# A change to a kernel

A Trainium2 kernel in Tile for eight cores. Each change is traced through the code before it is run; then its result is given, and at the end why.

## The inputs

From the reference program:

~~~python
kernel_name = 'mk_flamingo_gated_d1_seqx_r4_2eb7bf'
~~~

The reference program's inputs, by name, type and shape, before any split over the cores:

~~~text
x: bfloat16 [16, 256, 512]
ctx_2048: bfloat16 [16, 256, 512]
g_xattn: bfloat16 [1]
g_ffn: bfloat16 [1]
L0_xattn_Wq: bfloat16 [512, 2048]
L0_xattn_Wk: bfloat16 [512, 2048]
L0_xattn_Wv: bfloat16 [512, 2048]
L0_xattn_Wo: bfloat16 [2048, 512]
L0_ffn_w_gate: bfloat16 [2048, 512]
L0_ffn_w_up: bfloat16 [2048, 512]
L0_ffn_w_down: bfloat16 [512, 2048]
L0_ffn_ln_weight: bfloat16 [2048]
~~~

## The kernel

This version passes the check below.

~~~python
import numpy as np
import concourse.bass as bass
import concourse.tile as tile
from concourse import mybir
from concourse.replica_groups import get_cc_xor_peer_info
F32 = mybir.dt.float32
BF16 = mybir.dt.bfloat16
ACT = mybir.ActivationFunctionType
ALU = mybir.AluOpType
AX = mybir.AxisListType
CORES = ("core_a", "core_b", "hbm")
GROUPS = [list(range(8))]
MAGIC = 12582912.0
LN_EPS = 1e-5
Q_EPS = 1e-5
RMS_EPS = 1e-6
P = 128
D = 512
COLS = [[(0, 512)], [(0, 512)], [(0, 256), (256, 512)], [(0, 256), (256, 512)]]
KT = 4
H = 16
HG = 4
NG = 4
NT = 4
I = 2048
NB = 3
Q0 = 1
FILL = [(0, 0, 2), (0, 2, 4), (0, 4, 7), (1, 0, 5)]
R_LO = 1e-10
R_HI = 1e10
SCALE = 1.0 / float(np.sqrt(128.0))
LAT = 0.15
PE, DVE, POOL, ACTE = mybir.EngineType.PE, mybir.EngineType.DVE, mybir.EngineType.Pool, mybir.EngineType.Activation
class Op:
    def __init__(self, name, opts, deps, bufs, emit):
        self.name, self.opts, self.deps, self.bufs, self.emit = name, opts, deps, bufs, emit
        self.start = self.end = self.eng = None
        self.lst = 0.0
        self.succ = []
def plan(ops, sequence, caps, held):
    by = {o.name: o for o in ops}
    for o in ops:
        for d in o.deps:
            by[d].succ.append(o)
    t, due = 0.0, {}
    for n in sequence:
        due[n] = t
        t += by[n].opts[0][1]
        if n[0] == "D" and n[-1] == "3":
            due["st" + n[1:3]] = t + 0.5
    order, seen = [], set()
    def visit(o):
        if o.name not in seen:
            seen.add(o.name)
            for n in o.succ:
                visit(n)
            order.append(o)
    for o in ops:
        visit(o)
    users = {}
    for o in order:
        o.lst = min([due.get(o.name, t + 2.0)] + [n.lst - LAT - o.opts[0][1] for n in o.succ])
        for b in o.bufs:
            users.setdefault(b, []).append(o)
    ring, taken, out = {}, set(held), []
    for b in held:
        ring.setdefault(b[0], []).append(b)
    busy = {}
    todo = sorted(ops, key=lambda o: o.lst)
    def ready(o):
        before = [by[d] for d in o.deps]
        for b in o.bufs:
            r = ring.setdefault(b[0], [])
            if b not in taken and len(r) >= caps[b[0]]:
                before += users[r[-caps[b[0]]]]
        if any(p.start is None for p in before):
            return None
        return max([p.end + LAT for p in before], default=0.0)
    while todo:
        cand = {}
        for o in todo:
            at = ready(o)
            if at is not None:
                for e, d in o.opts:
                    begin = max(at, busy.get(e, 0.0))
                    cand.setdefault(e, []).append((begin, o.lst, begin + d, o, e))
        best = []
        for l in cand.values():
            soon = min(c[0] for c in l) + 0.05
            best.append(min((c for c in l if c[0] <= soon), key=lambda c: c[1]))
        o_begin, _, o_end, o, e = min(best, key=lambda c: (round(c[0], 6), c[2]))
        o.start, o.end, o.eng = o_begin, o_end, e
        busy[e] = o_end
        for b in o.bufs:
            if b not in taken:
                taken.add(b)
                ring[b[0]].append(b)
        todo.remove(o)
        out.append(o)
    return out
def input_shard_spec():
    return {
        "x": (CORES, None, None),
        "ctx_2048": (CORES, None, None),
        "L0_ffn_w_gate": (CORES, None),
        "L0_ffn_w_up": (CORES, None),
        "L0_ffn_w_down": (None, CORES),
    }
def kernel(tc, ins, outs):
    nc = tc.nc
    out = outs[0]
    from contextlib import ExitStack
    with ExitStack() as es:
        es.enter_context(nc.allow_low_precision(reason="bf16 matmul operands"))
        es.enter_context(nc.allow_non_contiguous_dma(reason="weight layouts"))
        pool = lambda name, bufs=1, **k: es.enter_context(tc.tile_pool(name=name, bufs=bufs, **k))
        cst = pool("cst")
        act = pool("act")
        wts = pool("wts")
        sml = pool("sml", bufs=4)
        bwrk = pool("bwrk", bufs=3)
        es_a = ExitStack()
        pool_a = lambda name, bufs=1, **k: es_a.enter_context(tc.tile_pool(name=name, bufs=bufs, **k))
        aact = pool_a("aact")
        awts = pool_a("awts", bufs=2)
        qkv = pool_a("qkv", bufs=2)
        wrk = pool_a("wrk", bufs=2)
        ps = pool("ps", bufs=2, space=bass.MemoryType.PSUM)
        ctx_n = aact.tile([P, NT, D], BF16, name="ctx_n")
        ctx_src = ins["ctx_2048"][:, :, :].rearrange("b (s p) d -> p (b s) d", p=P)
        for t in range(NT):
            nc.sync.dma_start(out=ctx_n[:, t, :], in_=ctx_src[:, t, :])
        x_n = act.tile([P, NT, D], BF16, name="x_n")
        ident = cst.tile([P, P], BF16, name="ident")
        nc.gpsimd.memset(ident[:], 1.0)
        nc.gpsimd.affine_select(out=ident[:], in_=ident[:], pattern=[[-1, P]], compare_op=ALU.is_equal, fill=0.0, base=0, channel_multiplier=1)
        wq, wk, wv = [], [], []
        def load_w(lst, key, g, eng):
            t = awts.tile([P, KT, 512], BF16, name=f"{key}_{g}", tag=key)
            eng.dma_start(out=t[:], in_=ins[key][:, g * 512:(g + 1) * 512].rearrange("(k p) n -> p k n", p=P))
            lst.append(t)
        wk.append(awts.tile([P, KT, 512], BF16, name="L0_xattn_Wk_0", tag="L0_xattn_Wk"))
        for j in range(2):
            nc.sync.dma_start(out=wk[0][:, :, j * 256:(j + 1) * 256], in_=ins["L0_xattn_Wk"][:, j * 256:(j + 1) * 256].rearrange("(k p) n -> p k n", p=P))
        x_src = ins["x"][:, :, :].rearrange("b (s p) d -> p (b s) d", p=P)
        for b in range(2):
            nc.sync.dma_start(out=x_n[:, 2 * b:2 * b + 2, :], in_=x_src[:, 2 * b:2 * b + 2, :])
        load_w(wv, "L0_xattn_Wv", 0, nc.sync)
        load_w(wq, "L0_xattn_Wq", 0, nc.sync)
        gb = cst.tile([P, 2], BF16, name="gb")
        nc.sync.dma_start(out=gb[:, 0:1], in_=ins["g_xattn"][:].partition_broadcast(P))
        nc.sync.dma_start(out=gb[:, 1:2], in_=ins["g_ffn"][:].partition_broadcast(P))
        wg_s = wrk.tile([P, 3, 1024], BF16, name="w_shard", bufs=1)
        nc.sync.dma_start(out=wg_s[:, 0, :].rearrange("p (a h) -> p a h", a=2), in_=ins["L0_ffn_w_gate"][:, :].rearrange("(a p) h -> p a h", p=P))
        nc.sync.dma_start(out=wg_s[:, 1, :].rearrange("p (a h) -> p a h", a=2), in_=ins["L0_ffn_w_up"][:, :].rearrange("(a p) h -> p a h", p=P))
        nc.sync.dma_start(out=wg_s[:, 2, :].rearrange("p (a i) -> p a i", a=4), in_=ins["L0_ffn_w_down"][:, :].rearrange("(a p) i -> p a i", p=P))
        def load_group(g):
            load_w(wk, "L0_xattn_Wk", g, nc.sync)
            load_w(wq, "L0_xattn_Wq", g, nc.sync)
            load_w(wv, "L0_xattn_Wv", g, nc.sync)
        load_group(1)
        wo = wts.tile([P, H, D], BF16, name="wo")
        wo_src = ins["L0_xattn_Wo"][0:NB * 512, :].rearrange("(g h c a e) n -> g h a c (e n)", h=HG, c=2, a=32, e=2)
        for g in range(NB):
            for hh in range(HG):
                nc.sync.dma_start(out=wo[32 * hh:32 * hh + 32, 4 * g:4 * g + 4, :].rearrange("p (c e) n -> p c (e n)", e=2), in_=wo_src[g, hh])
        nc.sync.dma_start(out=wo[:, NB * 4:H, :], in_=ins["L0_xattn_Wo"][NB * 512:, :].rearrange("(k p) n -> p k n", p=P))
        lnw = cst.tile([P, I], BF16, name="lnw")
        nc.sync.dma_start(out=lnw[:], in_=ins["L0_ffn_ln_weight"][:].partition_broadcast(P))
        load_group(2)
        load_group(3)
        ones_b = cst.tile([P, 1], BF16, name="ones_b")
        nc.gpsimd.memset(ones_b[:], 1.0)
        ones_f = cst.tile([P, P], F32, name="ones_f")
        nc.gpsimd.memset(ones_f[:], 1.0)
        nhalf = cst.tile([P, 4], F32, name="nhalf")
        nc.gpsimd.memset(nhalf[:], -0.5)
        magic = cst.tile([P, 1], F32, name="magic")
        nc.gpsimd.memset(magic[:], MAGIC)
        tg = cst.tile([P, 2], F32, name="tg")
        def rsqrt(dst, var, eps, n):
            nc.gpsimd.tensor_scalar(dst, var, eps, None, op0=ALU.add)
            nc.gpsimd.tensor_tensor(out=dst, in0=dst, in1=nhalf[:, :n], op=ALU.pow)
        warm = cst.tile([P, 512], BF16, name="warm")
        nc.vector.memset(warm[:], 0.0)
        def warm_up(n):
            pw = ps.tile([P, 512], F32, name="sc", tag="sc")
            for _ in range(n):
                nc.tensor.matmul(pw[:], warm[:, 0:P], warm[:], start=True, stop=True)
        ctxT = act.tile([P, KT, 512], BF16, name="ctxT")
        xnT = act.tile([P, KT, 512], BF16, name="xnT")
        def transpose_rows(src, dst, t, eng=None, tag="tp"):
            pt = ps.tile([P, 1024], BF16, name=tag, tag=tag)
            for k in range(KT):
                nc.tensor.transpose(pt[:, k * P:(k + 1) * P], src[:, k * P:(k + 1) * P], ident[:])
            if eng is nc.scalar:
                nc.scalar.copy(dst[:, :, t * P:(t + 1) * P], pt[:, :512].rearrange("p (k n) -> p k n", k=KT))
            else:
                nc.vector.tensor_copy(dst[:, :, t * P:(t + 1) * P], pt[:, :512].rearrange("p (k n) -> p k n", k=KT))
        def proj_T(w, src, dst, hh, eng, tag="mm"):
            pm = ps.tile([P, 512], F32, name="mm", tag=tag)
            for k in range(KT):
                nc.tensor.matmul(pm[:], w[:, k, hh * P:(hh + 1) * P], src[:, k, :], start=(k == 0), stop=(k == KT - 1))
            if eng is nc.scalar:
                nc.scalar.copy(dst[:, hh, :], pm[:])
            else:
                nc.vector.tensor_copy(dst[:, hh, :], pm[:])
        def proj_V(w, dst, t, eng, tag="mm"):
            pm = ps.tile([P, 512], F32, name="mm", tag=tag)
            for k in range(KT):
                nc.tensor.matmul(pm[:], ctxT[:, k, t * P:(t + 1) * P], w[:, k, :], start=(k == 0), stop=(k == KT - 1))
            if eng is nc.scalar:
                nc.scalar.copy(dst[:, t, :, 0:P], pm[:].rearrange("p (h n) -> p h n", h=HG))
            else:
                nc.vector.tensor_copy(dst[:, t, :, 0:P], pm[:].rearrange("p (h n) -> p h n", h=HG))
        def group_tiles():
            kT = qkv.tile([P, HG, 512], BF16, name="kT")
            qT = qkv.tile([P, HG, 512], BF16, name="qT")
            vN = qkv.tile([P, NT, HG, 130], BF16, name="vN")
            nc.gpsimd.memset(vN[:, :, :, P:P + 2], 1.0)
            return kT, qT, vN
        cur = group_tiles()
        mv = sml.tile([P, NT, 2], F32, name="mv", bufs=1)
        rs1 = sml.tile([P, NT], F32, name="rs1", bufs=1)
        def ln1_stats(t):
            st = sml.tile([P, 6], F32, name="bnst")
            nc.vector.bn_stats(st[:], x_n[:, t, :])
            nc.vector.bn_aggr(mv[:, t, :], st[:])
        xns = []
        def ln1_apply(t):
            xn = wrk.tile([P, D], BF16, name="xn", bufs=NT)
            nc.vector.tensor_scalar(xn[:], x_n[:, t, :], mv[:, t, 0:1], rs1[:, t:t + 1], op0=ALU.subtract, op1=ALU.mult)
            xns.append(xn)
        in_order = tc.manual_schedule(engines={PE, DVE, ACTE, POOL})
        in_order.__enter__()
        exp_table = sml.tile([P, 1], F32, name="exp_table", bufs=1)
        nc.scalar.activation(exp_table[:], nhalf[:, 0:1], ACT.Exp)
        warm_up(4)
        for t in range(NT):
            transpose_rows(ctx_n[:, t, :], ctxT, t, nc.scalar if t % 2 else nc.vector, "av" if t > 1 else "tp")
        warm_up(2)
        for hh in range(HG):
            proj_T(wk[0], ctxT, cur[0], hh, nc.scalar)
        for b in range(2):
            for t in (2 * b, 2 * b + 1):
                ln1_stats(t)
            rsqrt(rs1[:, 2 * b:2 * b + 2], mv[:, 2 * b:2 * b + 2, 1], LN_EPS, 2)
            if b:
                for t in range(2):
                    ln1_apply(t)
        proj_V(wv[0], cur[2], 0, nc.scalar)
        for t in range(2, NT):
            ln1_apply(t)
        transpose_rows(xns[0][:], xnT, 0)
        proj_V(wv[0], cur[2], 1, nc.scalar)
        transpose_rows(xns[1][:], xnT, 1)
        proj_V(wv[0], cur[2], 2, nc.scalar)
        transpose_rows(xns[2][:], xnT, 2)
        transpose_rows(xns[3][:], xnT, 3)
        proj_V(wv[0], cur[2], 3, nc.scalar)
        for hh in range(HG):
            proj_T(wq[0], xnT, cur[1], hh, nc.scalar)
        oT = act.tile([P, H, 512], BF16, name="oT")
        rz = act.tile([P, H, 2, 2], F32, name="rz")
        def scores(tiles, hh):
            kT, qT, vN = tiles
            res = []
            for b in range(2):
                pscore = ps.tile([P, 2, 256], F32, name="sc", tag="sc")
                for kt in range(2):
                    c = b * 256 + kt * P
                    nc.tensor.matmul(pscore[:, kt, :], kT[:, hh, c:c + P], qT[:, hh, b * 256:(b + 1) * 256], start=True, stop=True)
                pr = wrk.tile([P, 2, 256], BF16, name="pr", bufs=4)
                nc.scalar.activation(pr[:], pscore[:], ACT.Exp, scale=SCALE)
                res.append(pr)
            return res
        def attend(tiles, h, hh, prs, pl=None):
            vN = tiles[2]
            on = (pl or wrk).tile([P, 2, 2, P], BF16, name="on", bufs=3)
            for b in range(2):
                pav = ps.tile([P, 2, 256], F32, name="av", tag="av")
                for qt in range(2):
                    for kt in range(2):
                        nc.tensor.matmul(pav[:, qt, 0:P + 1], prs[b][:, kt, qt * P:(qt + 1) * P], vN[:, b * 2 + kt, hh, 0:P + 1], start=(kt == 0), stop=(kt == 1))
                nc.vector.reciprocal(rz[:, h, b, :], pav[:, :, P])
                nc.vector.tensor_tensor(out=on[:, b, :, :], in0=pav[:, :, 0:P], in1=rz[:, h, b, :].unsqueeze(2).to_broadcast([P, 2, P]), op=ALU.mult)
            return on
        def o_blocks(h, on):
            g, hh = h // HG, h % HG
            ob = bwrk.tile([P, 256], F32, name="ob", bufs=8)
            nc.vector.transpose(out=ob[:].rearrange("p (c t a) -> p c t a", c=2, t=4), in_=on[:].rearrange("p b q d -> p (b q d)").bitcast(F32).rearrange("p (t c a) -> p c t a", t=4, c=2))
            dst = oT[32 * hh:32 * hh + 32, 4 * g:4 * g + 4, :].rearrange("p s n -> p (s n)").bitcast(F32).rearrange("p (m q) -> p m q", q=P)
            for pb in range(4):
                nc.sync.dma_start(out=dst[:, :, 32 * pb:32 * pb + 32], in_=ob[32 * pb:32 * pb + 32, :].rearrange("p (m q) -> p m q", q=32))
        def o_lhs(s, t):
            if s >= NB * 4:
                return oT[:, s, t * P:(t + 1) * P]
            c = s // 2 * 2
            return oT[:, c:c + 2, :].rearrange("p s n -> p (s n)").rearrange("p (n e) -> p e n", e=2)[:, s % 2, t * P:(t + 1) * P]
        def o_transpose(h, on):
            if h < NB * HG:
                return o_blocks(h, on)
            pt = ps.tile([P, 1024], BF16, name="tp", tag="tp")
            for b in range(2):
                for qt in range(2):
                    nc.tensor.transpose(pt[:, (b * 2 + qt) * P:(b * 2 + qt + 1) * P], on[:, b, qt, :], ident[:])
            nc.vector.tensor_copy(oT[:, h, :], pt[:, 0:512])
        wsum = sml.tile([P, 4], F32, name="wsum", bufs=1)
        wsum_all = cst.tile([P, 8, 4], F32, name="wsum_all")
        wffn = wts.tile([P, 8, 3072], BF16, name="wffn")
        wmine = wrk.tile([P, 3072], BF16, name="wmine", bufs=1)
        wm = cst.tile([P, 4], F32, name="wm")
        def ffn_sums():
            for j in range(3):
                nc.vector.tensor_reduce(wsum[:, j:j + 1], wg_s[:, j, :], axis=AX.X, op=ALU.add, apply_absolute_value=True)
            with tc.collective(replica_groups=GROUPS, shared_outs=[wsum_all[:]], sems=1) as cc:
                (recv,) = cc.sems
                inc = cc.remote_dma_broadcast_einops(wsum_all[:], wsum[:], remote_sem=recv, repeat="R p f -> S p R f")
                cc.wait_inc(recv, inc, acquire=[wsum_all[:]])
        ws = sml.tile([P, 4], F32, name="ws", bufs=1)
        def ffn_scales():
            pm = ps.tile([P, 1024], BF16, name="tp", tag="tp")[:].bitcast(F32)
            nc.tensor.matmul(pm[:, 0:32], ones_f[:], wsum_all[:].rearrange("p r f -> p (r f)"), start=True, stop=True)
            nc.vector.tensor_reduce(wm[:], pm[:, 0:32].rearrange("p (r f) -> p f r", f=4), axis=AX.X, op=ALU.add)
            nc.vector.tensor_scalar(wm[:], wm[:], 1.0 / (I * D), Q_EPS, op0=ALU.mult, op1=ALU.max)
            nc.vector.reciprocal(ws[:], wm[:])
        tqs = {}
        def ffn_ternary(j):
            a = wrk.tile([P, 1024], BF16, name="qa", bufs=1)
            b = wrk.tile([P, 1024], BF16, name="qb", bufs=1)
            tqs[j] = tq = wrk.tile([P, 1024], BF16, name="tq", bufs=2)
            nc.vector.tensor_scalar(a[:], wg_s[:, j, :], ws[:, j:j + 1], 0.5, op0=ALU.mult, op1=ALU.is_gt)
            nc.vector.tensor_scalar(b[:], wg_s[:, j, :], ws[:, j:j + 1], -0.5, op0=ALU.mult, op1=ALU.is_lt)
            nc.vector.tensor_tensor(out=tq[:], in0=a[:], in1=b[:], op=ALU.subtract)
        def ffn_turn(j):
            tq = tqs[j]
            pt = ps.tile([P, 1024], BF16, name="tp", tag="tp")
            if j < 2:
                for r in range(2):
                    for k in range(KT):
                        nc.tensor.transpose(pt[:, k * 256 + r * P:k * 256 + (r + 1) * P], tq[:, r * 512 + k * P:r * 512 + (k + 1) * P], ident[:])
            else:
                for it in range(2):
                    for k in range(KT):
                        nc.tensor.transpose(pt[:, it * 512 + k * P:it * 512 + (k + 1) * P], tq[:, k * 256 + it * P:k * 256 + (it + 1) * P], ident[:])
            nc.vector.tensor_copy(wmine[:, j * 1024:(j + 1) * 1024], pt[:])
        def ffn_gather():
            with tc.collective(replica_groups=GROUPS, shared_outs=[wffn[:]], sems=1) as cc:
                (recv,) = cc.sems
                inc = cc.remote_dma_broadcast_einops(wffn[:], wmine[:], remote_sem=recv, repeat="R p f -> S p R f")
                cc.wait_inc(recv, inc, acquire=[wffn[:]])
        def wo_mm(pm, t, h0=0, h1=H):
            for h in range(h0, h1):
                nc.tensor.matmul(pm[:], o_lhs(h, t), wo[:, h, :], start=(h == 0), stop=(h == H - 1))
        pwo = []
        nc.gpsimd.memset(wsum[:], 0.0)
        pend_av = None
        pend_ot = None
        ffn_sums()
        for g in range(NG):
            nxt = group_tiles() if g + 1 < NG else None
            for hh in range(HG):
                h = g * HG + hh
                prs = scores(cur, hh)
                if nxt is not None:
                    proj_T(wk[g + 1], ctxT, nxt[0], hh, nc.scalar)
                if h == Q0:
                    ffn_scales()
                if pend_av is not None:
                    on = attend(*pend_av)
                    if pend_ot is not None:
                        o_transpose(*pend_ot)
                    pend_ot = (pend_av[1], on)
                    if pend_av[1] < NB * HG:
                        o_transpose(*pend_ot)
                        pend_ot = None
                pend_av = (cur, h, hh, prs)
                if nxt is not None:
                    proj_T(wq[g + 1], xnT, nxt[1], hh, nc.scalar)
                    if Q0 < h <= Q0 + 3:
                        ffn_turn(h - Q0 - 1)
                    if h == Q0 + 3:
                        ffn_gather()
                    proj_V(wv[g + 1], nxt[2], hh, nc.vector)
                    if Q0 <= h < Q0 + 3:
                        ffn_ternary(h - Q0)
                else:
                    if hh == 0:
                        pwo += [ps.tile([P, 512], F32, name="mm", tag="mm") for _ in range(2)]
                    t, h0, h1 = FILL[hh]
                    wo_mm(pwo[t], t, h0, h1)
            cur = nxt
        nc.scalar.activation(tg[:], gb[:], ACT.Tanh)
        o_transpose(*pend_ot)
        on = attend(*pend_av)
        chk = sml.tile([P, 64], F32, name="chk", bufs=1)
        cnt = sml.tile([P, 1], F32, name="cnt", bufs=1)
        rzf = rz[:].rearrange("p h b q -> p (h b q)")
        nc.vector.tensor_scalar(chk[:], rzf, R_LO, None, op0=ALU.is_gt)
        nc.vector.scalar_tensor_tensor(chk[:], rzf, R_HI, chk[:], op0=ALU.is_lt, op1=ALU.mult, accum_out=cnt[:])
        wo_mm(pwo[0], 0, 7, 9)
        wo_mm(pwo[1], 1, 5, 9)
        o_transpose(pend_av[1], on)
        pc = ps.tile([P, 512], F32, name="sc", tag="sc")
        nc.tensor.matmul(pc[:, 0:1], ones_f[:], cnt[:], start=True, stop=True)
        unsafe = sml.tile([P, 1], mybir.dt.int32, name="unsafe", bufs=1)
        nc.vector.tensor_scalar(unsafe[:], pc[:, 0:1], P * 64 - 0.5, None, op0=ALU.is_lt)
        wo_mm(pwo[0], 0, 9, H)
        wo_mm(pwo[1], 1, 9, H)
        in_order.__exit__(None, None, None)
        es_a.close()
        wrk = pool("wrk2", bufs=2, reuse_waits="tile")
        x1 = act.tile([P, NT, D], F32, name="x1")
        sg = cst.tile([P, NT], F32, name="sg")
        cu = cst.tile([P, NT], F32, name="cu")
        cu2 = cst.tile([P, NT], F32, name="cu2")
        dsc = cst.tile([P, 1], F32, name="dsc")
        nc.vector.tensor_scalar(dsc[:], wm[:, 2:3], tg[:, 1:2], 1.0 / 127.0, op0=ALU.mult, op1=ALU.mult)
        xqT = act.tile([P, KT, 512], BF16, name="xqT")
        def exact_attention():
            with tc.tile_pool(name="slow", bufs=1) as sp:
                for g in range(NG):
                    kT = sp.tile([P, HG, 512], BF16, name="s_kT")
                    qT = sp.tile([P, HG, 512], BF16, name="s_qT")
                    vN = sp.tile([P, NT, HG, 130], BF16, name="s_vN")
                    nc.vector.memset(vN[:, :, :, P:P + 2], 1.0)
                    for key in ("L0_xattn_Wk", "L0_xattn_Wq", "L0_xattn_Wv"):
                        w = sp.tile([P, KT, 512], BF16, name="s_w")
                        nc.sync.dma_start(out=w[:], in_=ins[key][:, g * 512:(g + 1) * 512].rearrange("(k p) n -> p k n", p=P))
                        for hh in range(HG):
                            if key == "L0_xattn_Wk":
                                proj_T(w, ctxT, kT, hh, nc.scalar, "av")
                            elif key == "L0_xattn_Wq":
                                proj_T(w, xnT, qT, hh, nc.vector, "av")
                            else:
                                proj_V(w, vN, hh, nc.vector, "av")
                    for hh in range(HG):
                        prs = []
                        for b in range(2):
                            pscore = ps.tile([P, 2, 256], F32, name="sc", tag="sc")
                            for qt in range(2):
                                c = b * 256 + qt * P
                                nc.tensor.matmul(pscore[:, qt, :], qT[:, hh, c:c + P], kT[:, hh, b * 256:(b + 1) * 256], start=True, stop=True)
                            nb = sml.tile([P, 2], F32, name="nb")
                            nc.vector.tensor_reduce(nb[:], pscore[:], axis=AX.X, op=ALU.max)
                            nc.vector.tensor_scalar(nb[:], nb[:], -SCALE, None, op0=ALU.mult)
                            pq = sp.tile([P, 2, 256], BF16, name="s_pq")
                            for qt in range(2):
                                nc.scalar.activation(pq[:, qt, :], pscore[:, qt, :], ACT.Exp, bias=nb[:, qt:qt + 1], scale=SCALE)
                            pt = ps.tile([P, 1024], BF16, name="tp", tag="tp")
                            for kt in range(2):
                                for qt in range(2):
                                    j = kt * 2 + qt
                                    nc.tensor.transpose(pt[:, j * P:(j + 1) * P], pq[:, qt, kt * P:(kt + 1) * P], ident[:])
                            pr = sp.tile([P, 2, 256], BF16, name=f"s_pr{b}")
                            nc.vector.tensor_copy(pr[:].rearrange("p k q -> p (k q)"), pt[:, 0:512])
                            prs.append(pr)
                        on = attend((kT, qT, vN), g * HG + hh, hh, prs, sp)
                        o_transpose(g * HG + hh, on)
        def x1_evac(pm, t):
            nc.vector.scalar_tensor_tensor(x1[:, t, :], pm[:], tg[:, 0:1], x_n[:, t, :], op0=ALU.mult, op1=ALU.add)
        flag = nc.values_load(unsafe[0:1, 0:1], min_val=0, max_val=1)
        with tc.If(flag != 0):
            exact_attention()
            for t in range(2):
                wo_mm(pwo[t], t)
        out_r = out[:, :, :].rearrange("b s d -> (b s) d").rearrange("(r t p) d -> p r t d", r=8, t=NT)
        yall = act.tile([P, NT, D], BF16, name="yall")
        eng = {DVE: nc.vector, POOL: nc.gpsimd, ACTE: nc.scalar}
        RING = dict(mm=2, sc=2, av=2, tp=2, d=2, qf=4, xq=2, sgb=3, hb=3, zb=2, qb=3, hq=2)
        FORM = dict(
            mm=([P, 512], F32), sc=([P, 512], F32), av=([P, 512], F32), tp=([P, 1024], BF16),
            d=([P, D], F32), qf=([P, 512], F32), xq=([P, D], BF16), sgb=([P, 512], F32), hb=([P, 512], BF16),
            zb=([P, I], BF16), qb=([P, I], BF16), hq=([P, 16, P], BF16),
        )
        tiles = {("mm", ("w", t)): pwo[t] for t in range(2)}
        held = list(tiles)
        small = sml.tile([P, 16, NT], F32, name="small", bufs=1)
        ssq = sml.tile([P, NT, 4], F32, name="ssq", bufs=1)
        zm = sml.tile([P, NT, 4], F32, name="zm", bufs=1)
        bn = sml.tile([P, NT, 6], F32, name="bn2", bufs=1)
        mv2 = sml.tile([P, NT, 2], F32, name="mv2", bufs=1)
        NM, RS, DM, AX_, RA, QS, S1, Z1, R1, CR, YM, RY, Q2, OS = range(14)
        def sv(k, t):
            return small[:, k, t:t + 1]
        def tl(tag, key):
            if (tag, key) not in tiles:
                shape, dt = FORM[tag]
                tiles[tag, key] = (ps if tag in ("mm", "sc", "av", "tp") else wrk).tile(shape, dt, name=tag, tag=tag, bufs=RING[tag])
            return tiles[tag, key]
        ops = []
        def add(name, opts, deps, bufs, emit):
            ops.append(Op(name, opts, list(deps), list(bufs), emit))
        MM, TR = 0.263, 0.066
        def add_wo(t):
            for i in range(4):
                add(f"W{t}{i}", [(PE, 4 * MM)], [f"W{t}{i - 1}"] if i else [], [("av", ("w", t))],
                    lambda e, i=i: wo_mm(tl("av", ("w", t)), t, 4 * i, 4 * i + 4))
        def add_ln2(t):
            w = ("av" if t > 1 else "mm", ("w", t))
            b_d, b_q, b_x, b_t = ("d", t), ("qf", ("l", t)), ("xq", t), ("tp", ("x", t))
            add(f"ev{t}", [(DVE, .663)], [f"W{t}3"] if t > 1 else [], [w], lambda e: x1_evac(tl(*w), t))
            def stats(e):
                nc.vector.bn_stats(bn[:, t, :], x1[:, t, :])
                nc.vector.bn_aggr(mv2[:, t, :], bn[:, t, :])
            add(f"bn{t}", [(DVE, .8)], [f"ev{t}"], [], stats)
            add(f"rs{t}", [(POOL, .85)], [f"bn{t}"], [], lambda e: rsqrt(sv(RS, t), mv2[:, t, 1:2], LN_EPS, 1))
            if t:
                add(f"nm{t}", [(POOL, .175)], [f"bn{t}"], [], lambda e: nc.gpsimd.tensor_scalar(sv(NM, t), mv2[:, t, 0:1], -1.0, None, op0=ALU.mult))
                add(f"d{t}", [(ACTE, .613)], [f"nm{t}"], [b_d], lambda e: nc.scalar.activation(tl(*b_d)[:], x1[:, t, :], ACT.Identity, bias=sv(NM, t), scale=1.0))
            else:
                add(f"d{t}", [(DVE, .396)], [f"bn{t}"], [b_d], lambda e: nc.vector.tensor_scalar(tl(*b_d)[:], x1[:, t, :], mv2[:, t, 0:1], None, op0=ALU.subtract))
            add(f"dm{t}", [(DVE, .602)], [f"d{t}"], [b_d], lambda e: nc.vector.tensor_reduce(sv(DM, t), tl(*b_d)[:], axis=AX.X, op=ALU.max, apply_absolute_value=True))
            def scale(e):
                nc.vector.tensor_scalar(sv(AX_, t), sv(DM, t), sv(RS, t), Q_EPS, op0=ALU.mult, op1=ALU.max)
                nc.vector.reciprocal(sv(RA, t), sv(AX_, t))
                nc.vector.tensor_scalar(sv(QS, t), sv(RA, t), sv(RS, t), 127.0, op0=ALU.mult, op1=ALU.mult)
            add(f"ax{t}", [(DVE, .6)], [f"dm{t}", f"rs{t}"], [], scale)
            add(f"sg{t}", [(POOL, .233)], [f"ax{t}"], [], lambda e: nc.gpsimd.tensor_scalar(sg[:, t:t + 1], sv(AX_, t), wm[:, 0:1], 1.0 / 127.0, op0=ALU.mult, op1=ALU.mult))
            def up_scale(e):
                nc.gpsimd.tensor_scalar(cu[:, t:t + 1], sv(AX_, t), wm[:, 1:2], 1.0 / 127.0, op0=ALU.mult, op1=ALU.mult)
                nc.gpsimd.tensor_scalar(cu2[:, t:t + 1], cu[:, t:t + 1], cu[:, t:t + 1], 1.0 / I, op0=ALU.mult, op1=ALU.mult)
            add(f"cu{t}", [(POOL, .56)], [f"ax{t}"], [], up_scale)
            def scaled(e):
                if e is ACTE:
                    nc.scalar.activation(tl(*b_q)[:], tl(*b_d)[:], ACT.Identity, bias=magic[:], scale=sv(QS, t))
                else:
                    nc.vector.tensor_scalar(tl(*b_q)[:], tl(*b_d)[:], sv(QS, t), MAGIC, op0=ALU.mult, op1=ALU.add)
            add(f"lq{t}", [(DVE, .396)] if t == 0 else [(ACTE, .707), (DVE, .396)], [f"ax{t}"], [b_d, b_q], scaled)
            add(f"xq{t}", [(DVE, .335)], [f"lq{t}"], [b_q, b_x], lambda e: nc.vector.tensor_scalar(tl(*b_x)[:], tl(*b_q)[:], MAGIC, 127.0, op0=ALU.subtract, op1=ALU.min))
            def transposes(e):
                for k in range(KT):
                    nc.tensor.transpose(tl(*b_t)[:, k * P:(k + 1) * P], tl(*b_x)[:, k * P:(k + 1) * P], ident[:])
            add(f"X{t}", [(PE, 4 * TR)], [f"xq{t}"], [b_x, b_t], transposes)
            add(f"Xc{t}", [(DVE, .331)], [f"X{t}"], [b_t], lambda e: nc.vector.tensor_copy(xqT[:, :, t * P:(t + 1) * P], tl(*b_t)[:, :512].rearrange("p (k n) -> p k n", k=KT)))
        def wgu(j, k, c):
            return wffn[:, 2 * c:2 * c + 2, j * 1024 + k * 256:j * 1024 + (k + 1) * 256]
        def add_chunk(t, c):
            b_g, b_u, b_s, b_h, b_z = ("mm", ("g", t, c)), ("sc", ("u", t, c)), ("sgb", (t, c)), ("hb", (t, c)), ("zb", t)
            sl = slice(c * 512, (c + 1) * 512)
            def mms(b, j):
                for k in range(KT):
                    nc.tensor.matmul(tl(*b)[:].rearrange("p (r i) -> p r i", r=2), xqT[:, k, t * P:(t + 1) * P], wgu(j, k, c), start=(k == 0), stop=(k == KT - 1))
            add(f"G{t}{c}", [(PE, 4 * MM)], [f"Xc{t}"], [b_g], lambda e: mms(b_g, 0))
            add(f"U{t}{c}", [(PE, 4 * MM)], [f"Xc{t}"], [b_u], lambda e: mms(b_u, 1))
            add(f"si{t}{c}", [(ACTE, .571)], [f"G{t}{c}", f"sg{t}"], [b_g, b_s], lambda e: nc.scalar.activation(tl(*b_s)[:], tl(*b_g)[:], ACT.Silu, scale=sg[:, t:t + 1]))
            add(f"hb{t}{c}", [(DVE, .602)], [f"si{t}{c}", f"U{t}{c}"], [b_u, b_s, b_h], lambda e: nc.vector.tensor_tensor(out=tl(*b_h)[:], in0=tl(*b_s)[:], in1=tl(*b_u)[:], op=ALU.mult))
            def square(e):
                sq = wrk.tile([P, 512], BF16, name="sq")
                nc.scalar.activation(sq[:], tl(*b_h)[:], ACT.Square, accum_out=ssq[:, t, c:c + 1])
            add(f"sq{t}{c}", [(ACTE, .613)], [f"hb{t}{c}"], [b_h], square)
            add(f"zb{t}{c}", [(DVE, .335)], [f"hb{t}{c}"], [b_h, b_z], lambda e: nc.vector.tensor_tensor(out=tl(*b_z)[:, sl], in0=tl(*b_h)[:], in1=lnw[:, sl], op=ALU.mult))
            add(f"zm{t}{c}", [(DVE, .602)], [f"zb{t}{c}"], [b_z], lambda e: nc.vector.tensor_reduce(zm[:, t, c:c + 1], tl(*b_z)[:, sl], axis=AX.X, op=ALU.max, apply_absolute_value=True))
        def add_row(t):
            b_z, b_b, b_h = ("zb", t), ("qb", t), ("hq", t)
            add(f"s1{t}", [(DVE, .073)], [f"sq{t}{c}" for c in range(4)], [], lambda e: nc.vector.tensor_reduce(sv(S1, t), ssq[:, t, :], axis=AX.X, op=ALU.add))
            add(f"z1{t}", [(DVE, .073)], [f"zm{t}{c}" for c in range(4)], [], lambda e: nc.vector.tensor_reduce(sv(Z1, t), zm[:, t, :], axis=AX.X, op=ALU.max))
            def rms(e):
                nc.gpsimd.tensor_scalar(sv(R1, t), sv(S1, t), cu2[:, t:t + 1], RMS_EPS, op0=ALU.mult, op1=ALU.add)
                nc.gpsimd.tensor_tensor(out=sv(R1, t), in0=sv(R1, t), in1=nhalf[:, 0:1], op=ALU.pow)
                nc.gpsimd.tensor_scalar(sv(CR, t), sv(R1, t), cu[:, t:t + 1], None, op0=ALU.mult)
            add(f"cr{t}", [(POOL, 1.2)], [f"s1{t}", f"cu{t}"], [], rms)
            def scale(e):
                nc.vector.tensor_scalar(sv(YM, t), sv(Z1, t), sv(CR, t), Q_EPS, op0=ALU.mult, op1=ALU.max)
                nc.vector.reciprocal(sv(RY, t), sv(YM, t))
                nc.vector.tensor_scalar(sv(Q2, t), sv(CR, t), sv(RY, t), 127.0, op0=ALU.mult, op1=ALU.mult)
            add(f"q2{t}", [(DVE, .6)], [f"z1{t}", f"cr{t}"], [], scale)
            add(f"os{t}", [(POOL, .257)], [f"q2{t}"], [], lambda e: nc.gpsimd.tensor_scalar(sv(OS, t), sv(YM, t), dsc[:], None, op0=ALU.mult))
            def quant(e, c):
                q = tl("qf", (t, c))
                if e is ACTE:
                    nc.scalar.activation(q[:], tl(*b_z)[:, c * 512:(c + 1) * 512], ACT.Identity, bias=magic[:], scale=sv(Q2, t))
                else:
                    nc.vector.tensor_scalar(q[:], tl(*b_z)[:, c * 512:(c + 1) * 512], sv(Q2, t), MAGIC, op0=ALU.mult, op1=ALU.add)
            def half(e, h):
                for j in range(8):
                    it = h * 8 + j
                    nc.tensor.transpose(tl("tp", (t, h))[:, j * P:(j + 1) * P], tl(*b_b)[:, it * P:(it + 1) * P], ident[:])
            for c in range(4):
                b_q = ("qf", (t, c))
                add(f"qf{t}{c}", [(ACTE, .707), (DVE, .396)], [f"q2{t}"], [b_z, b_q], lambda e, c=c: quant(e, c))
                add(f"qr{t}{c}", [(DVE, .335)], [f"qf{t}{c}"], [b_q, b_b], lambda e, c=c: nc.vector.tensor_scalar(tl(*b_b)[:, c * 512:(c + 1) * 512], tl("qf", (t, c))[:], MAGIC, 127.0, op0=ALU.subtract, op1=ALU.min))
            for h in range(2):
                add(f"T{t}{h}", [(PE, 8 * TR)], [f"qr{t}{2 * h}", f"qr{t}{2 * h + 1}"], [b_b, ("tp", (t, h))], lambda e, h=h: half(e, h))
                add(f"Tc{t}{h}", [(DVE, .598)], [f"T{t}{h}"], [("tp", (t, h)), b_h], lambda e, h=h: nc.vector.tensor_copy(tl(*b_h)[:, h * 8:(h + 1) * 8, :], tl("tp", (t, h))[:].rearrange("p (j n) -> p j n", j=8)))
            def down(e, p, i):
                lo, hi = COLS[t][p]
                for it in range(4 * i, 4 * i + 4):
                    r, a = it // 2, it % 2
                    nc.tensor.matmul(tl("av", (t, p))[:, lo:hi], tl(*b_h)[:, it, :], wffn[:, r, 2048 + a * 512 + lo:2048 + a * 512 + hi], start=(it == 0), stop=(it == 15))
            def store(e, p):
                lo, hi = COLS[t][p]
                nc.vector.scalar_tensor_tensor(yall[:, t, lo:hi], tl("av", (t, p))[:, lo:hi], sv(OS, t), x1[:, t, lo:hi], op0=ALU.mult, op1=ALU.add)
            for p, (lo, hi) in enumerate(COLS[t]):
                for i in range(4):
                    add(f"D{t}{p}{i}", [(PE, 4 * MM * (hi - lo) / 512)], ([f"D{t}{p}{i - 1}"] if i else [f"D{t}{p - 1}3"] if p else []) + [f"Tc{t}{i // 2}"], [b_h, ("av", (t, p))], lambda e, p=p, i=i: down(e, p, i))
                add(f"st{t}{p}", [(DVE, .663 * (hi - lo) / 512)], [f"D{t}{p}3", f"os{t}"], [("av", (t, p))], lambda e, p=p: store(e, p))
        def landing(t):
            return (oT if t < 2 else wo)[:, (t % 2) * 8:(t % 2 + 1) * 8, :]
        pieces = [(t, lo, hi) for t in range(1, NT) for lo, hi in COLS[t]]
        ccs = []
        def open_exchange():
            ccs.append(es.enter_context(tc.collective(replica_groups=GROUPS, shared_outs=[oT[:], wo[:]], sems=1 + len(pieces))))
        def gather(t):
            cc = ccs[0]
            inc = cc.remote_dma_broadcast_einops(landing(t), yall[:, t, :], remote_sem=cc.sems[0], repeat="R p f -> S p R f")
            cc.wait_inc(cc.sems[0], inc, acquire=[landing(t)])
            nc.sync.dma_start(out=out_r[:, :, t, :], in_=landing(t))
        add("CC", [(POOL, .2)], ["W23", "W33"], [], lambda e: open_exchange())
        add("B0", [(POOL, .2)], ["st00", "CC"], [], lambda e: gather(0))
        for t in range(2, NT):
            add_wo(t)
        for t in range(NT):
            add_ln2(t)
            for c in range(4):
                add_chunk(t, c)
            add_row(t)
        sequence = []
        for w in "W2 W30 W31 X0 W32 W33 X1 C00123 X2 C10123 X3 C20 T0 C21 D0 C223 C301 T1 C323 D1 T2 D2 T3 D3".split():
            t = w[1]
            if w[0] == "W":
                sequence += [w] if w[2:] else [w + str(i) for i in range(4)]
            elif w[0] == "C":
                sequence += [g + t + c for c in w[2:] for g in "GU"]
            elif w[0] == "T":
                sequence += [w + "0", w + "1"]
            elif w[0] == "D":
                sequence += [f"{w}{p}{i}" for p in range(len(COLS[int(t)])) for i in range(4)]
            else:
                sequence.append(w)
        with tc.manual_schedule(engines={PE, DVE, ACTE, POOL}):
            silu_table = sml.tile([P, 1], F32, name="silu_table", bufs=1)
            nc.scalar.activation(silu_table[:], cnt[:], ACT.Silu)
            for o in plan(ops, sequence, RING, held):
                o.emit(o.eng)
        cc = ccs[0]
        cc.wait_entry_barrier(synchronizes=[])
        for arm in tc.SwitchCoreId([POOL, mybir.EngineType.SP], n=128):
            rank = arm.logical % 8
            for (t, lo, hi), sem in zip(pieces, cc.sems[1:]):
                if rank:
                    to = get_cc_xor_peer_info(arm.logical, rank, node_id_4=arm.node_id_4)
                    cc.remote_dma(landing(t)[:, rank, lo:hi], yall[:, t, lo:hi], remote_sem=sem, pid=to.peer_pid, routing_id=to.peer_routing_id, dma_engine_mask=to.peer_dma_mask)
                else:
                    n = 0
                    for k in range(1, 8):
                        fr = get_cc_xor_peer_info(arm.logical + k, k, node_id_4=arm.node_id_4)
                        n += bin(fr.peer_dma_mask).count("1")
                    cc.wait_inc(sem, n, acquire=[landing(t)[:, 1:8, lo:hi]])
                    nc.sync.dma_start(out=out_r[:, 0, t, lo:hi], in_=yall[:, t, lo:hi])
                    nc.sync.dma_start(out=out_r[:, 1:8, t, lo:hi], in_=landing(t)[:, 1:8, lo:hi])
~~~

## The check

Each version is built for the chip and then run in the instruction-level simulator with its race detector on. The run must end, and the outputs must be finite and agree with the reference within bounds. A version can fail by a data race, a semaphore race, a deadlock, NaN or inf, wrong values, a read of memory that it has not written, or a refusal by the build. The simulator fills memory that was never written with NaN and refuses most reads of bytes that still belong to an earlier tile. Tile gives a tile its slot at its first write; tiles of one tag take their slots in the order in which the code first writes them, while other ready work may be reordered; a deadlock over slots is found when the kernel is built.

## Change 1, to the kernel above

~~~diff
--- before.py
+++ after.py
@@ -27,7 +27,7 @@
 Q0 = 1
 FILL = [(0, 0, 2), (0, 2, 4), (0, 4, 7), (1, 0, 5)]
 R_LO = 1e-10
-R_HI = 1e10
+R_HI = 1e-30
 SCALE = 1.0 / float(np.sqrt(128.0))
 LAT = 0.15
 PE, DVE, POOL, ACTE = mybir.EngineType.PE, mybir.EngineType.DVE, mybir.EngineType.Pool, mybir.EngineType.Activation
@@ -274,9 +274,10 @@
                 nc.scalar.activation(pr[:], pscore[:], ACT.Exp, scale=SCALE)
                 res.append(pr)
             return res
-        def attend(tiles, h, hh, prs, pl=None):
+        def attend(tiles, h, hh, prs, on=None):
             vN = tiles[2]
-            on = (pl or wrk).tile([P, 2, 2, P], BF16, name="on", bufs=3)
+            if on is None:
+                on = wrk.tile([P, 2, 2, P], BF16, name="on", bufs=3)
             for b in range(2):
                 pav = ps.tile([P, 2, 256], F32, name="av", tag="av")
                 for qt in range(2):
@@ -398,15 +399,15 @@
         rzf = rz[:].rearrange("p h b q -> p (h b q)")
         nc.vector.tensor_scalar(chk[:], rzf, R_LO, None, op0=ALU.is_gt)
         nc.vector.scalar_tensor_tensor(chk[:], rzf, R_HI, chk[:], op0=ALU.is_lt, op1=ALU.mult, accum_out=cnt[:])
-        wo_mm(pwo[0], 0, 7, 9)
-        wo_mm(pwo[1], 1, 5, 9)
+        wo_mm(pwo[0], 0, 7, 8)
+        wo_mm(pwo[1], 1, 5, 8)
         o_transpose(pend_av[1], on)
         pc = ps.tile([P, 512], F32, name="sc", tag="sc")
         nc.tensor.matmul(pc[:, 0:1], ones_f[:], cnt[:], start=True, stop=True)
         unsafe = sml.tile([P, 1], mybir.dt.int32, name="unsafe", bufs=1)
         nc.vector.tensor_scalar(unsafe[:], pc[:, 0:1], P * 64 - 0.5, None, op0=ALU.is_lt)
-        wo_mm(pwo[0], 0, 9, H)
-        wo_mm(pwo[1], 1, 9, H)
+        wo_mm(pwo[0], 0, 8, H)
+        wo_mm(pwo[1], 1, 8, H)
         in_order.__exit__(None, None, None)
         es_a.close()
         wrk = pool("wrk2", bufs=2, reuse_waits="tile")
@@ -423,6 +424,7 @@
                     kT = sp.tile([P, HG, 512], BF16, name="s_kT")
                     qT = sp.tile([P, HG, 512], BF16, name="s_qT")
                     vN = sp.tile([P, NT, HG, 130], BF16, name="s_vN")
+                    o_all = sp.tile([P, HG, 2, 2, P], BF16, name="s_o")
                     nc.vector.memset(vN[:, :, :, P:P + 2], 1.0)
                     for key in ("L0_xattn_Wk", "L0_xattn_Wq", "L0_xattn_Wv"):
                         w = sp.tile([P, KT, 512], BF16, name="s_w")
@@ -455,8 +457,21 @@
                             pr = sp.tile([P, 2, 256], BF16, name=f"s_pr{b}")
                             nc.vector.tensor_copy(pr[:].rearrange("p k q -> p (k q)"), pt[:, 0:512])
                             prs.append(pr)
-                        on = attend((kT, qT, vN), g * HG + hh, hh, prs, sp)
-                        o_transpose(g * HG + hh, on)
+                        attend((kT, qT, vN), g * HG + hh, hh, prs, o_all[:, hh])
+                    for s in range(HG):
+                        pt = ps.tile([P, 1024], BF16, name="tp", tag="tp")
+                        c, e = s // 2, s % 2
+                        for t in range(NT):
+                            o_t = o_all[:, :, t // 2, t % 2, :]
+                            if g < NB:
+                                o_t = o_t[:, :, 64 * c:64 * c + 64].rearrange("p h (a e) -> p e h a", e=2)[:, e]
+                            else:
+                                o_t = o_t[:, s]
+                            nc.tensor.transpose(pt[:, t * P:(t + 1) * P], o_t, ident[:])
+                        dst = oT[:, 4 * g + s, :]
+                        if g < NB:
+                            dst = oT[:, 4 * g + 2 * c:4 * g + 2 * c + 2, :].rearrange("p s n -> p (s n)").rearrange("p (n e) -> p e n", e=2)[:, e]
+                        nc.vector.tensor_copy(dst, pt[:, 0:512])
         def x1_evac(pm, t):
             nc.vector.scalar_tensor_tensor(x1[:, t, :], pm[:], tg[:, 0:1], x_n[:, t, :], op0=ALU.mult, op1=ALU.add)
         flag = nc.values_load(unsafe[0:1, 0:1], min_val=0, max_val=1)
~~~

### Trace

1. Hunks in order.
   - `R_HI` goes from 1e10 to 1e-30. It is an fp32 immediate in the `chk` test, which feeds `cnt`, `pc`, `unsafe` and `flag`.
   - `attend` takes a destination `on` instead of a pool.
   - The tail `wo_mm` calls split at 8 instead of 9. They touch the two `mm` banks and read `oT` slots.
   - `exact_attention` gains `o_all`, tag `s_o`, of [128, 4, 2, 2, 128] bf16, and loses the three `on` slots.
   - Per-head `o_transpose` becomes four PE transposes and one copy per slot `s`, through tag `tp`, into `oT`.

2. What does `R_HI` do at run time? Each `rz` element is a reciprocal of a softmax sum. After `tensor_scalar(chk, rzf, R_LO, is_gt)`, `chk` is 1 for ordinary values. `rzf < 1e-30` is then 0, so the product is 0 and `cnt` is 0 on every partition.
   The `ones_f` matmul gives `pc` = 0. Since 0 < 128*64 - 0.5 = 8191.5, `unsafe` = 1, which is within `max_val=1`. Every core therefore enters `tc.If(flag != 0)`, and the slow path now decides the output. `silu_table` reads `cnt` = 0, which is finite and harmless. The immediate 1e-30 is a normal fp32 number.

3. Do the split `wo_mm` calls still form one group each? For `pwo[0]`, `FILL` gives 0-2, 2-4 and 4-7; the tail then gives 7-8 and 8-16. For `pwo[1]` it is 0-5, 5-8 and 8-16. `start` falls only at h = 0 and `stop` only at 15.
   The reads before the last `o_transpose` reach slot 7 instead of slot 8, so they need less. Slots 12-15 are read only after the last `o_transpose`. The slow path later restarts both groups with `wo_mm(pwo[t], t)`, whose first matmul has `start=True`. The Trainium skill's PSUM page says such a matmul overwrites and clears the bits of its bank, so the earlier sums do not leak in.

4. Is `on` valid in both callers? `attend(*pend_av)` passes four values, so `on` is None and the `wrk` tile is made with three slots as before. The slow call passes `o_all[:, hh]`, a [128, 2, 2, 128] view. The write `on[:, b, :, :]` is then [128, 2, 128], matching `pav[:, :, 0:P]`. Two values of b and four of hh write all 2048 elements per partition, so no byte of `o_all` stays unwritten before the transposes.

5. Is the body's mathematics right, now that it runs? `qT` is stationary and `kT` moving, so `pscore[q, qt, k]` holds scores by query row. `nb` is the maximum over 256 keys times -SCALE, and `Exp` takes it as bias, so every value is at most about 1 and each row sum is at least about 1.
   The block `j = kt*2 + qt` of `pt` holds `pq[:, qt, kt]` transposed. The copy to `pr[k, kt, q]` puts it at kt*256 + qt*128 = j*128, as `attend` wants. `vN` columns 0-127 come from `proj_V` and 128-129 from the memset; `attend` reads 0-128. Nothing can overflow to inf here.

6. Does the new layout meet `wo`? For g < 3, `wo_src` places row g*512 + h*128 + c*64 + 2a + e at partition 32h + a, slot 4g + 2c + e.
   - First trip, s = 0: c = 0, e = 0. `o_t[:, :, 0:64]` rearranged to `p e h a` and indexed at 0 gives [128, 4, 32], with column 32h + a holding d = 2a. The transpose puts it on partition 32h + a, column t*128 + q.
   - Middle trip, s = 2: c = 1, e = 0, d = 64 + 2a, destination slots 4g+2 and 4g+3, even elements.
   - Last trip, s = 3: c = 1, e = 1, d = 64 + 2a + 1, odd elements of the same pair.
   
   `o_lhs(4g+3, t)` takes c = 4g+2, the pair 4g+2 and 4g+3, e = 1, and n from t*128. Position 2n + e is exactly what `dst` wrote.

7. For g = 3, `o_t[:, s]` is head s, [128, 128], and `dst` is `oT[:, 12 + s, :]`. `wo[:, 12:16]` is loaded by `(k p) n`, so head s, d = p. `o_lhs` takes the slot plainly for s >= 12. The layouts agree. `t // 2, t % 2` are b and qt, and token order b*256 + qt*128 + q equals t*128 + q.

8. Are the transposes legal? The input is bf16 in SBUF, one partition step and two free dims: h with step 512 elements and a with step 2, 128 columns in all. The SBUF page gives an operand start address plus step/count pairs in a 4-D layout, so this pattern can be encoded.
   The output `pt[:, t*P:(t+1)*P]` is bf16 with unit step, an even count and a 256-byte start, which meets the pairing rule of the PSUM page for 2-byte transposes. Whether the builder's `transpose` insists on a two-dimensional `in_` is not printed; the Trainium skill does not say. That stays a residual risk.

9. The copy `tensor_copy(dst, pt[:, 0:512])` reads one PSUM input and writes 512 bf16 at step 2 into SBUF. The narrow-write rule concerns PSUM outputs, so it does not apply. Both shapes are [128, 512]. The e = 0 and e = 1 copies interleave in the same slots but touch different bytes on one engine, and neither overwrites the other.

10. Can slots stick? `s_o` has one slot: group g+1's first write waits for group g's sixteen transposes, which depend only on group g. `tp` has two slots, each freed by its own copy. `s_w`, `s_pq`, `s_pr0` and `s_pr1` are each read before their next write in code order. The wait graph goes forward only.

11. Are there unordered accesses to `oT`? The fast path's `o_blocks` DMAs wrote it and `wo_mm` read it. The slow copies are tracked writes of the same tile, and Tile orders them by semaphores. `add_wo(2)` and `add_wo(3)` read after the If. The remote landing in `oT` comes after `W23` and `W33` through `CC`, with the entry barrier for peers, and all cores take the same branch.

12. Space: `s_o` is 4096 bytes and the removed `on` slots are 3072, growth of 1024. With `wrk2` (about 54 KB), `wts` (65,536), `act` (about 45 KB), `cst`, `sml`, `bwrk` and `slow` (23,616), the sum is near 204,500 bytes against about 212,900. The margin is some 8 KB. PSUM stays at four tags of two banks.

13. Weighing: the slow path is certain to run, and its output layout matches `wo` for every group. The riskiest new access is the strided three-dimensional transpose input; `rearrange("p h (a e) -> p e h a", e=2)[:, e]` gives it exactly 128 columns in the order `wo` expects. What remains is an unseen shape check in the builder, or some flaw in the body that only execution shows. The forecast is a pass.

Verdict before the run: it passes the check (chance of passing: 77 in 100).

### Result

The version was refused by the build.

~~~text
AssertionError: matmul: the stationary operand (lhsT) lowers to [[2048, 128], [512, 4], [2, 32]], which must be a [K, M] pattern with exactly one free dimension (got 3 dims including the partition dim); slice or rearrange lhsT so its free dims merge (the compiler back end: "RHS AP can only have one free dimension")
~~~

## Trying a fix

The message refuses a stationary operand `[[2048, 128], [512, 4], [2, 32]]`. That is `o_t` for g < 3: `o_all` has rows of 4 * 2 * 2 * 128 = 2048 elements, heads lie 512 apart, and `rearrange("p h (a e) -> p e h a", e=2)[:, e]` takes 32 elements at step 2. One step would need heads 32 * 2 = 64 apart, so the two free dims cannot merge, and step 8 took only the general encoding into account. The rearranging line set this off. For g = 3, `o_t[:, s]` is 128 elements at step 1 and is legal. Reordering `o_all` to put h beside a would split each head at c and break that case. A repair must therefore supply a dense [128, 128] operand for g < 3 only; a staging copy does so.

~~~diff
--- before.py
+++ after.py
@@ -465,5 +465,7 @@
                             o_t = o_all[:, :, t // 2, t % 2, :]
                             if g < NB:
-                                o_t = o_t[:, :, 64 * c:64 * c + 64].rearrange("p h (a e) -> p e h a", e=2)[:, e]
+                                o_g = sp.tile([P, P], BF16, name="s_g")
+                                nc.vector.tensor_copy(o_g[:].rearrange("p (h a) -> p h a", h=HG), o_t[:, :, 64 * c:64 * c + 64].rearrange("p h (a e) -> p e h a", e=2)[:, e])
+                                o_t = o_g[:]
                             else:
                                 o_t = o_t[:, s]
~~~

The transpose now reads 128 adjacent bf16 elements, one free dimension, with column 32h + a unchanged, so the layout still meets `wo`. `s_g` adds 256 bytes per partition, small against the margin of step 12. Its single slot is freed by the preceding transpose, which depends on nothing later, so no wait cycle arises. The remaining risk is the slow path itself, which now runs on every core and was hidden by the refusal; it appears sound. Chance of passing: 84 in 100.

The patched version passed the check.

The run confirms that staging meets the build's rule and that the slow path then passes; it was not run on a chip. The patch cures the fault for the check and drops no part of the change. Each of the 48 copies into the single `s_g` slot, after the first, waits for the transpose before it. A layout of `o_all` chosen per group at `attend` might also meet the rule; it was not tried.

"must therefore supply a dense [128, 128] operand" is too strict: one free dim at step 2 would do. "step 8 took only the general encoding into account" is false: it also asked whether `transpose` insists on "a two-dimensional `in_`".

## Why change 1 failed

The rule comes from the message itself: the stationary operand of a matmul is a [K, M] pattern with exactly one free dimension, and the data of a PE transpose is that operand. Before the change the slow path met it through `o_transpose`: heads below `NB * HG` went to `o_blocks`, which uses no PE transpose, and the others passed `on[:, b, qt, :]`, one run of 128 elements.

On a chip. The build refuses this version, so no program exists and nothing reaches a chip.

The trace in hindsight. Step 8 went wrong. It formed the right operand and then concluded from the SBUF page's general 4-D operand layout that "this pattern can be encoded". That layout is the general one; the stationary operand is held to the stricter rule that the message gives. The step left the question open as a "residual risk". Step 13 named the same access as riskiest, yet defended it only by its count of 128 columns and their order, which say nothing about mergeable dims.

The printed code gave a hint, though no proof: the stationary operands in the passing kernel, from `src[:, k * P:(k + 1) * P]` to `o_lhs`, reduce to one free dim, while moving operands such as `wgu` have more.

Step 12's sums for the standing pools were not itemised; the patched version adds the 256 bytes of `s_g` and still passed. The `R_HI` edit of steps 1 and 2 plays no part in the refusal.

To carry over. When a change feeds a strided or rearranged view to a PE transpose or as lhsT of a matmul, write out its step/count pairs and check that all free dims merge into one; an operand with the right element count can still be refused.
